# A change to a kernel

A Trainium2 kernel in raw Bass. Each change is traced through the code before it is run; then its result is given, and at the end why.

## The inputs

From the reference program:

~~~python
kernel_name = 'mk_flamingo_gated_d1_seqx_r4_35ea8f'
~~~

The reference program's inputs, by name, type and shape:

~~~text
x: float32 [2, 512, 1024]
ctx_4096: float32 [2, 1024, 1024]
g_xattn: float32 [1]
g_ffn: float32 [1]
L0_xattn_x1_scale: float32 [1]
L0_xattn_x1_zp: float32 [1]
L0_xattn_x2_scale: float32 [1]
L0_xattn_x2_zp: float32 [1]
L0_ffn_W: float32 [1024, 1024]
L0_ffn_b: float32 [1024]
L0_ffn_A: float32 [8, 16, 1024]
L0_ffn_B: float32 [8, 1024, 16]
L0_ffn_router_W: float32 [8, 1024]
L0_ffn_router_b: float32 [8]
~~~

## The kernel

This version passes the check below.

~~~python
from contextlib import ExitStack
import concourse.bass as bass
from concourse import mybir
P = 128
F32 = mybir.dt.float32
F32R = mybir.dt.float32r
F16 = mybir.dt.float16
U8 = mybir.dt.uint8
ALU = mybir.AluOpType
ACT = mybir.ActivationFunctionType
AX_X = mybir.AxisListType.X
LN_EPS = 1e-5
Q_MID = 128
Q_START = 34 + 144 + 1
LORA_SCALING = 2.0
S1, Z1, S2, Z2, GX, GF = range(6)
def gated_block(nc, x, ctx, scalars, w_t, a_t, b_t, bias, router_t, router_b, out):
    B, S, D = x.shape
    O = w_t.shape[1]
    ER = a_t.shape[1]
    E = router_t.shape[1]
    R = ER // E
    K = D // P
    TB = S // P
    T = B * TB
    NH = O // 512
    HB = K // NH
    Q_ROWS = S - 1 - Q_START
    XS = T - 1
    assert (P, ER, NH, TB, B) == (128, 128, 2, 4, 2) and D == O
    q_cols = [(max(Q_START - j * P, 0), min(S - 1 - j * P, P)) for j in range(TB)]
    q_tiles = [j for j in range(TB) if q_cols[j][1] > q_cols[j][0]]
    with ExitStack() as stack:
        def sb(name, shape, dt=F32):
            return stack.enter_context(nc.sbuf_tensor(name, shape, dt))
        def ps(name, shape, dt=F32):
            return stack.enter_context(nc.psum_tensor(name, shape, dt))
        def sem(name):
            return stack.enter_context(nc.semaphore(name))
        x_sb = sb("x_sb", [P, XS, D])
        raw = sb("raw", [P, 4, 1024])
        ctx_u8 = sb("ctx_u8", [P, 2, D], U8)
        ctx_q = sb("ctx_q", [P, K, D], F16)
        ctx_colsum = sb("ctx_colsum", [P, D], F16)
        xq_u8 = sb("xq_u8", [P, D], U8)
        xq_rows = sb("xq_rows", [P, D], F16)
        xq_t = sb("xq_t", [P, TB, K, P], F16)
        corr = sb("corr", [P, D])
        w_hi = sb("w_hi", [P, K, O], F32R)
        w_lo = sb("w_lo", [P, K, O], F32R)
        a_hi = sb("a_hi", [P, K, ER], F32R)
        a_lo = sb("a_lo", [P, K, ER], F32R)
        b_hi = sb("b_hi", [P, O], F32R)
        b_lo = sb("b_lo", [P, O], F32R)
        xhat = sb("xhat", [P, D])
        xt_hi = sb("xt_hi", [P, TB, K, P], F32R)
        xt_lo = sb("xt_lo", [P, TB, K, P], F32R)
        t_hi = sb("t_hi", [P, S], F32R)
        t_lo = sb("t_lo", [P, S], F32R)
        gbias = sb("gbias", [P, O])
        router_sb = sb("router_sb", [P, K, E])
        rb_sb = sb("rb_sb", [1, E])
        ident16 = sb("ident16", [P, P], F16)
        ident32 = sb("ident32", [P, P])
        ones16 = sb("ones16", [P, P], F16)
        one32 = sb("one32", [1, 1])
        neg_half = sb("neg_half", [P, 1])
        mid_neg = sb("mid_neg", [P, 1])
        par = sb("par", [P, 6])
        inv_s = sb("inv_s", [P, 2])
        inv_in = sb("inv_in", [P, 2])
        neg_inv = sb("neg_inv", [P, 1])
        th = sb("th", [P, 2])
        gain = sb("gain", [P, 4])
        gtmp = sb("gtmp", [P, 1])
        dz = sb("dz", [P, 2])
        stats = sb("stats", [P, 2 * T, NH, 6])
        mv = sb("mv", [P, 2 * T, 2])
        var_eps = sb("var_eps", [P, 2 * T])
        rstd = sb("rstd", [P, 2 * T])
        q_scale = sb("q_scale", [P, T])
        q_mean = sb("q_mean", [P, T])
        q_bias = sb("q_bias", [P, T])
        row_sum = sb("row_sum", [P, T])
        row_corr = sb("row_corr", [P, T])
        q_part = sb("q_part", [P, len(q_tiles), K])
        q_sum = sb("q_sum", [P, K])
        z_row = sb("z_row", [1, E])
        z_nmax = sb("z_nmax", [1, 1])
        z_exp = sb("z_exp", [1, E])
        z_tot = sb("z_tot", [1, 1])
        z_inv = sb("z_inv", [1, 1])
        route_row = sb("route_row", [1, ER])
        route = sb("route", [P, 1])
        acc = [[ps(f"acc{s}{n}", [P, 512]) for n in range(NH)] for s in range(2)]
        tr = [ps(f"tr{h}", [P, 512]) for h in range(2)]
        t_ps = ps("t_ps", [P, 512])
        misc = ps("misc", [P, 512])
        logits_ps = misc[0:1, 0:E]
        route_ps = misc[:, 64:65]
        x_in = [sem(f"x_in{t}") for t in range(T)]
        raw_in = [sem(f"raw_in{s}") for s in range(4)]
        par_in = sem("par_in")
        bias_in = sem("bias_in")
        router_in = sem("router_in")
        rb_in = sem("rb_in")
        out_done = sem("out_done")
        ident_set = sem("ident_set")
        consts_set = sem("consts_set")
        inv_ready = sem("inv_ready")
        th_ready = sem("th_ready")
        gsteps = sem("gsteps")
        stats_done = sem("stats_done")
        mv_done = sem("mv_done")
        var_ready = sem("var_ready")
        rstd_ready = sem("rstd_ready")
        coef_step = sem("coef_step")
        coef_ready = sem("coef_ready")
        xq_u8_ready = sem("xq_u8_ready")
        xq_rows_ready = sem("xq_rows_ready")
        xq_tr = sem("xq_tr")
        xq_t_ready = sem("xq_t_ready")
        ctx_u8_ready = sem("ctx_u8_ready")
        ctx_q_ready = sem("ctx_q_ready")
        colsum_done = sem("colsum_done")
        c_ps = sem("c_ps")
        corr_ready = sem("corr_ready")
        row_corr_ready = sem("row_corr_ready")
        x_corrected = sem("x_corrected")
        p1_done = sem("p1_done")
        x1_done = sem("x1_done")
        xhat_ready = sem("xhat_ready")
        xt_ps = sem("xt_ps")
        xt_hi_ready = sem("xt_hi_ready")
        xt_lo_ready = sem("xt_lo_ready")
        w_hi_ready = sem("w_hi_ready")
        w_lo_done = sem("w_lo_done")
        w_lo_dve = sem("w_lo_dve")
        gbias_ready = sem("gbias_ready")
        xb_ready = sem("xb_ready")
        tt_ps = sem("tt_ps")
        q_ready = sem("q_ready")
        logits_done = sem("logits_done")
        z_ready = sem("z_ready")
        nmax_ready = sem("nmax_ready")
        exp_ready = sem("exp_ready")
        z_inv_ready = sem("z_inv_ready")
        route_row_ready = sem("route_row_ready")
        route_done = sem("route_done")
        route_ready = sem("route_ready")
        t_hi_ready = sem("t_hi_ready")
        t_lo_ready = sem("t_lo_ready")
        p2_done = sem("p2_done")
        final_done = sem("final_done")
        halfk = K // 2
        w_view = w_t.rearrange("(k p) o -> p k o", p=P)
        a_view = a_t.rearrange("(k p) r -> p k r", p=P)
        a_pieces = [(a_view[:, h * halfk:(h + 1) * halfk, :], a_hi[:, h * halfk:(h + 1) * halfk, :],
                     a_lo[:, h * halfk:(h + 1) * halfk, :]) for h in range(2)]
        pieces = [(w_view[:, 2 * kk:2 * kk + 2, n * 512:(n + 1) * 512],
                   w_hi[:, 2 * kk:2 * kk + 2, n * 512:(n + 1) * 512],
                   w_lo[:, 2 * kk:2 * kk + 2, n * 512:(n + 1) * 512])
                  for n in range(NH) for kk in range(K // 2)]
        pieces += a_pieces
        pieces += [(b_t[:, n * 512:(n + 1) * 512], b_hi[:, n * 512:(n + 1) * 512],
                    b_lo[:, n * 512:(n + 1) * 512]) for n in range(NH)]
        NPIECES = len(pieces)
        W_HALF = K // 2
        W_PIECES = NH * W_HALF
        BY_DVE = (6,)
        def use_of_ctx(c):
            return c if c < K else c + NPIECES
        def use_of_piece(i):
            return K + i
        def raw_piece(i):
            u = use_of_piece(i) % 4
            src = pieces[i][0]
            if len(src.shape) == 3:
                m = src.shape[1]
                return raw[:, u, 0:m * src.shape[2]].rearrange("p (m n) -> p m n", m=m)
            return raw[:, u, 0:src.shape[1]]
        def wait_low(eng, i):
            eng.wait_ge(w_lo_done, len([m for m in range(i + 1) if m not in BY_DVE]))
            if [m for m in BY_DVE if m <= i]:
                eng.wait_ge(w_lo_dve, len([m for m in BY_DVE if m <= i]))
        block = stack.enter_context(nc.Block())
        @block.sync
        def _(sp):
            def load_x(t):
                sp.dma_start(x_sb[:, t % XS, :], x[t // TB, (t % TB) * P:(t % TB + 1) * P, :]).then_inc(x_in[t], 16)
            def load_ctx(c):
                u = use_of_ctx(c)
                if K > c >= 4:
                    sp.wait_ge(ctx_u8_ready, c - 3)
                if c >= K:
                    if c - K < 4:
                        wait_low(sp, NPIECES - 4 + c - K)
                    else:
                        sp.wait_ge(ctx_u8_ready, c - 3)
                sp.dma_start(raw[:, u % 4, :], ctx[c // K, (c % K) * P:(c % K + 1) * P, :]).then_inc(raw_in[u % 4], 16)
            def load_piece(i):
                if i < 4:
                    sp.wait_ge(ctx_u8_ready, K - 3 + i)
                else:
                    wait_low(sp, i - 4)
                sp.dma_start(raw_piece(i), pieces[i][0]).then_inc(raw_in[use_of_piece(i) % 4], 16)
            sp.dma_start(par[:, :], scalars.broadcast_to([P, 6])).then_inc(par_in, 16)
            load_x(0)
            load_ctx(0)
            load_x(1)
            for c in range(1, 5):
                load_ctx(c)
            load_x(2)
            for c in range(5, 7):
                load_ctx(c)
            load_x(3)
            load_ctx(7)
            for i in range(NPIECES):
                load_piece(i)
                if i == W_PIECES:
                    sp.dma_start(router_sb[:, :, :], router_t.rearrange("(k p) e -> p k e", p=P)).then_inc(router_in, 16)
                    sp.dma_start(rb_sb[:, :], router_b).then_inc(rb_in, 16)
                    sp.dma_start(gbias[:, :], bias.broadcast_to([P, O])).then_inc(bias_in, 16)
            for t in range(TB, XS):
                load_x(t)
            for c in range(K, B * K):
                load_ctx(c)
            def store(t):
                for n in range(NH):
                    sp.wait_ge(final_done, NH * t + n + 1)
                    sl = slice(n * 512, (n + 1) * 512)
                    sp.dma_start(out[t // TB, (t % TB) * P:(t % TB + 1) * P, sl],
                                 x_sb[:, t % XS, sl]).then_inc(out_done, 16)
            store(0)
            sp.wait_ge(out_done, 16 * NH)
            load_x(XS)
            for t in range(1, T):
                store(t)
            sp.wait_ge(out_done, 16 * NH * T)
        @block.gpsimd
        def _(pool):
            nc.gpsimd.memset(neg_half[:, :], -0.5).then_inc(consts_set, 1)
            nc.gpsimd.memset(mid_neg[:, :], -float(Q_MID)).then_inc(consts_set, 1)
            nc.gpsimd.memset(ident16[:, :], 0.0).then_inc(ident_set, 1)
            nc.gpsimd.memset(ident32[:, :], 0.0).then_inc(ident_set, 1)
            nc.gpsimd.memset(ones16[:, :], 1.0).then_inc(consts_set, 1)
            nc.gpsimd.memset(one32[:, :], 1.0).then_inc(consts_set, 1)
            pool.wait_ge(ident_set, 2)
            for m in (ident16, ident32):
                nc.gpsimd.affine_select(out=m[:, :], in_=m[:, :], compare_op=ALU.not_equal, fill=1.0, base=0,
                                        pattern=[[-1, P]], channel_multiplier=1).then_inc(ident_set, 1)
            pool.wait_ge(consts_set, 1)
            def rsqrt(i, n):
                pool.wait_ge(var_ready, n + 1)
                nc.gpsimd.tensor_tensor(rstd[:, i:i + 1], var_eps[:, i:i + 1], neg_half[:, :],
                                        ALU.pow).then_inc(rstd_ready, 1)
            def piece_low(i):
                u = use_of_piece(i)
                pool.wait_ge(w_hi_ready, i + 1)
                pool.wait_ge(raw_in[u % 4], 16 * (u // 4 + 1))
                nc.gpsimd.tensor_tensor(pieces[i][2], raw_piece(i), pieces[i][1].bitcast(F32),
                                        ALU.subtract).then_inc(w_lo_done, 1)
            def add_bias(t):
                pool.wait_ge(xhat_ready, t + 1)
                nc.gpsimd.tensor_tensor(x_sb[:, t % XS, :], x_sb[:, t % XS, :], gbias[:, :], ALU.add).then_inc(xb_ready, 1)
            for n in range(TB):
                rsqrt(n, n)
            piece_low(0)
            rsqrt(T + 0, TB)
            piece_low(1)
            piece_low(2)
            rsqrt(T + 1, TB + 1)
            piece_low(3)
            piece_low(4)
            piece_low(5)
            rsqrt(T + 2, TB + 2)
            piece_low(7)
            rsqrt(T + 3, TB + 3)
            rsqrt(TB, T)
            for i in range(W_PIECES, NPIECES):
                piece_low(i)
            pool.wait_ge(gbias_ready, 1)
            add_bias(0)
            for n in (1, 2):
                rsqrt(TB + n, T + n)
            add_bias(1)
            add_bias(2)
            rsqrt(TB + 3, T + 3)
            add_bias(3)
            for t in range(TB, T):
                rsqrt(T + t, T + t)
                add_bias(t)
        @block.scalar
        def _(act):
            def quantise_x(t):
                act.wait_ge(coef_ready, t + 1)
                act.wait_ge(x_in[t], 16)
                if t >= 1:
                    act.wait_ge(xq_rows_ready, t)
                nc.scalar.activation(xq_u8[:, :], x_sb[:, t % XS, :], ACT.Identity, bias=q_bias[:, t:t + 1],
                                     scale=q_scale[:, t:t + 1]).then_inc(xq_u8_ready, 1)
                act.wait_ge(xq_u8_ready, t + 1)
                if t >= 1:
                    act.wait_ge(xq_tr, t)
                nc.scalar.activation(xq_rows[:, :], xq_u8[:, :], ACT.Identity, bias=mid_neg[:, :],
                                     accum_out=row_sum[:, t:t + 1]).then_inc(xq_rows_ready, 1)
            def quantise_ctx(c):
                u = use_of_ctx(c)
                act.wait_ge(raw_in[u % 4], 16 * (u // 4 + 1))
                if c >= 2:
                    act.wait_ge(ctx_q_ready, c - 1)
                nc.scalar.activation(ctx_u8[:, c % 2, :], raw[:, u % 4, :], ACT.Identity, bias=par[:, Z2:Z2 + 1],
                                     scale=inv_s[:, 1:2]).then_inc(ctx_u8_ready, 1)
            def piece_high(i):
                u = use_of_piece(i)
                act.wait_ge(raw_in[u % 4], 16 * (u // 4 + 1))
                nc.scalar.activation(pieces[i][1], raw_piece(i), ACT.Copy).then_inc(w_hi_ready, 1)
            def xt_high(t):
                for h in range(2):
                    act.wait_ge(xt_ps, 2 * t + h + 1)
                    nc.scalar.activation(xt_hi[:, t % TB, h * HB:(h + 1) * HB, :],
                                         tr[h][:, :].rearrange("p (k r) -> p k r", r=P),
                                         ACT.Copy).then_inc(xt_hi_ready, 1)
            def correction(b):
                for n in range(NH):
                    act.wait_ge(c_ps, NH * b + n + 1)
                    if n == 0 and b:
                        act.wait_ge(x_corrected, TB * b)
                    nc.scalar.activation(corr[:, n * 512:(n + 1) * 512], (misc, t_ps)[n][:, :], ACT.Copy,
                                         scale=gain[:, 1:2]).then_inc(corr_ready, 1)
            def scaled_bias():
                act.wait_ge(bias_in, 16)
                act.wait_ge(th_ready, 1)
                nc.scalar.activation(gbias[:, :], gbias[:, :], ACT.Copy, scale=th[:, 1:2]).then_inc(gbias_ready, 1)
            def router_exp(b):
                act.wait_ge(nmax_ready, b + 1)
                nc.scalar.activation(z_exp[:, :], z_row[:, :], ACT.Exp, bias=z_nmax[:, :],
                                     accum_out=z_tot[:, :]).then_inc(exp_ready, 1)
            act.wait_ge(par_in, 16)
            nc.scalar.activation(th[:, :], par[:, GX:GF + 1], ACT.Tanh).then_inc(th_ready, 1)
            act.wait_ge(inv_ready, 1)
            act.wait_ge(consts_set, 2)
            quantise_ctx(0)
            quantise_x(0)
            quantise_x(1)
            for c in range(1, K):
                quantise_ctx(c)
            quantise_x(2)
            act.wait_ge(gsteps, 6)
            correction(0)
            piece_high(0)
            quantise_x(3)
            for i in range(1, 4):
                piece_high(i)
            xt_high(0)
            piece_high(4)
            piece_high(5)
            xt_high(1)
            piece_high(6)
            piece_high(7)
            xt_high(2)
            for i in range(W_PIECES, NPIECES):
                piece_high(i)
            xt_high(3)
            scaled_bias()
            quantise_x(4)
            quantise_ctx(K)
            quantise_ctx(K + 1)
            router_exp(0)
            for c in range(K + 2, K + 4):
                quantise_ctx(c)
            quantise_x(5)
            for c in range(K + 4, 2 * K):
                quantise_ctx(c)
            quantise_x(6)
            correction(1)
            quantise_x(7)
            for t in range(TB, T):
                xt_high(t)
            router_exp(1)
        @block.vector
        def _(dve):
            def statistics(i, t, n):
                for h in range(NH):
                    nc.vector.bn_stats(stats[:, i, h, :], x_sb[:, t % XS, h * 512:(h + 1) * 512]).then_inc(stats_done, 1)
                dve.wait_ge(stats_done, NH * (n + 1))
                nc.vector.bn_aggr(mv[:, i, :], stats[:, i, :, :].rearrange("p h s -> p (h s)")).then_inc(mv_done, 1)
                dve.wait_ge(mv_done, n + 1)
                nc.vector.tensor_scalar(var_eps[:, i:i + 1], mv[:, i, 1:2], LN_EPS, None,
                                        ALU.add).then_inc(var_ready, 1)
            def ln1_stats(t, n):
                dve.wait_ge(x_in[t], 16)
                statistics(t, t, n)
            def ln1_coef(t, n):
                dve.wait_ge(rstd_ready, n + 1)
                nc.vector.tensor_scalar(q_scale[:, t:t + 1], rstd[:, t:t + 1], inv_s[:, 0:1], None, ALU.mult)
                nc.vector.tensor_scalar(q_mean[:, t:t + 1], rstd[:, t:t + 1], mv[:, t, 0:1], neg_inv[:, :],
                                        ALU.mult, ALU.mult).then_inc(coef_step, 1)
                dve.wait_ge(coef_step, t + 1)
                nc.vector.tensor_scalar(q_bias[:, t:t + 1], q_mean[:, t:t + 1], par[:, Z1:Z1 + 1], None,
                                        ALU.add).then_inc(coef_ready, 1)
            def transposed_xq(t):
                dve.wait_ge(xq_tr, t + 1)
                nc.vector.tensor_copy(xq_t[:, t % TB, :, :],
                                      tr[t % 2][:, :].bitcast(F16).rearrange("p (k r) -> p k r", r=P)
                                      ).then_inc(xq_t_ready, 1)
            def centre_ctx(c):
                k, b = c % K, c // K
                dve.wait_ge(ctx_u8_ready, c + 1)
                if k == 0 and b:
                    dve.wait_ge(p1_done, TB * b)
                nc.vector.tensor_scalar(ctx_q[:, k, :], ctx_u8[:, c % 2, :], -float(Q_MID), None,
                                        ALU.add).then_inc(ctx_q_ready, 1)
            def sum_ctx(c):
                k, b = c % K, c // K
                if k == 0:
                    return
                dve.wait_ge(ctx_q_ready, c + 1)
                if k == 1 and b:
                    dve.wait_ge(c_ps, NH * b)
                if k >= 2:
                    dve.wait_ge(colsum_done, (K - 1) * b + k - 1)
                nc.vector.tensor_tensor(ctx_colsum[:, :], ctx_q[:, 0, :] if k == 1 else ctx_colsum[:, :],
                                        ctx_q[:, k, :], ALU.add).then_inc(colsum_done, 1)
            def correct_x(t):
                dve.wait_ge(xq_rows_ready, t + 1)
                nc.vector.tensor_scalar(row_corr[:, t:t + 1], row_sum[:, t:t + 1], gain[:, 2:3], gain[:, 3:4],
                                        ALU.mult, ALU.add).then_inc(row_corr_ready, 1)
                dve.wait_ge(row_corr_ready, t + 1)
                dve.wait_ge(corr_ready, NH * (t // TB + 1))
                if t < TB:
                    dve.wait_ge(x1_done, NH * (t + 1))
                nc.vector.scalar_tensor_tensor(out=x_sb[:, t % XS, :], in0=x_sb[:, t % XS, :],
                                               scalar=row_corr[:, t:t + 1], in1=corr[:, :], op0=ALU.add,
                                               op1=ALU.add).then_inc(x_corrected, 1)
            def attention_out(t):
                if t < TB:
                    dve.wait_ge(xq_rows_ready, t + 1)
                else:
                    dve.wait_ge(x_corrected, t + 1)
                dve.wait_ge(p1_done, t + 1)
                for n in range(NH):
                    sl = x_sb[:, t % XS, n * 512:(n + 1) * 512]
                    nc.vector.scalar_tensor_tensor(out=sl, in0=acc[t % 2][n][:, :], scalar=gain[:, 0:1], in1=sl,
                                                   op0=ALU.mult, op1=ALU.add).then_inc(x1_done, 1)
            def ln2_stats(t, n):
                dve.wait_ge(x1_done, NH * (t + 1))
                dve.wait_ge(x_corrected, t + 1)
                statistics(T + t, t, n)
            def ln2_norm(t, n):
                dve.wait_ge(rstd_ready, n + 1)
                if t >= 1:
                    dve.wait_ge(xt_ps, 2 * t)
                nc.vector.tensor_scalar(xhat[:, :], x_sb[:, t % XS, :], mv[:, T + t, 0:1], rstd[:, T + t:T + t + 1],
                                        ALU.subtract, ALU.mult).then_inc(xhat_ready, 1)
            def xt_low(t):
                j = t % TB
                for h in range(2):
                    dve.wait_ge(xt_hi_ready, 2 * t + h + 1)
                    if j in q_tiles:
                        lo, hi = q_cols[j]
                        nc.vector.reduce_sum(q_part[:, q_tiles.index(j), h * HB:(h + 1) * HB],
                                             tr[h][:, :].rearrange("p (k r) -> p k r", r=P)[:, :, lo:hi], AX_X)
                    nc.vector.tensor_tensor(xt_lo[:, j, h * HB:(h + 1) * HB, :],
                                            tr[h][:, :].rearrange("p (k r) -> p k r", r=P),
                                            xt_hi[:, j, h * HB:(h + 1) * HB, :].bitcast(F32),
                                            ALU.subtract).then_inc(xt_lo_ready, 1)
            def query(b):
                dve.wait_ge(xt_lo_ready, 2 * TB * (b + 1))
                nc.vector.reduce_sum(q_sum[:, :], q_part[:, :, :].rearrange("p j k -> p k j"),
                                     AX_X).then_inc(q_ready, 1)
            def softmax(b):
                dve.wait_ge(logits_done, b + 1)
                if b == 0:
                    dve.wait_ge(rb_in, 16)
                nc.vector.scalar_tensor_tensor(out=z_row[:, :], in0=logits_ps, scalar=1.0 / Q_ROWS, in1=rb_sb[:, :],
                                               op0=ALU.mult, op1=ALU.add).then_inc(z_ready, 1)
                dve.wait_ge(z_ready, 2 * b + 1)
                nc.vector.reduce_max(z_nmax[:, :], z_row[:, :], AX_X).then_inc(z_ready, 1)
                dve.wait_ge(z_ready, 2 * b + 2)
                nc.vector.tensor_scalar(z_nmax[:, :], z_nmax[:, :], -1.0, None, ALU.mult).then_inc(nmax_ready, 1)
                dve.wait_ge(exp_ready, b + 1)
                nc.vector.reciprocal(z_inv[:, :], z_tot[:, :]).then_inc(z_inv_ready, 1)
                dve.wait_ge(z_inv_ready, b + 1)
                nc.vector.tensor_scalar(route_row[:, :].rearrange("p (e r) -> p e r", r=R),
                                        z_exp[:, :].unsqueeze(2).to_broadcast([1, E, R]),
                                        z_inv[:, :], LORA_SCALING, ALU.mult, ALU.mult).then_inc(route_row_ready, 1)
            def routed_t(b):
                dve.wait_ge(route_done, b + 1)
                nc.vector.tensor_copy(route[:, :], route_ps).then_inc(route_ready, 1)
                dve.wait_ge(route_ready, b + 1)
                dve.wait_ge(tt_ps, b + 1)
                nc.vector.tensor_scalar(t_hi[:, :], t_ps[:, :], route[:, :], None, ALU.mult).then_inc(t_hi_ready, 1)
                dve.wait_ge(t_hi_ready, b + 1)
                nc.vector.scalar_tensor_tensor(out=t_lo[:, :], in0=t_ps[:, :], scalar=route[:, :],
                                               in1=t_hi[:, :].bitcast(F32), op0=ALU.mult,
                                               op1=ALU.subtract).then_inc(t_lo_ready, 1)
            def final(t):
                dve.wait_ge(xb_ready, t + 1)
                for n in range(NH):
                    dve.wait_ge(p2_done, NH * t + n + 1)
                    sl = x_sb[:, t % XS, n * 512:(n + 1) * 512]
                    nc.vector.scalar_tensor_tensor(out=sl, in0=acc[t % 2][n][:, :], scalar=th[:, 1:2], in1=sl,
                                                   op0=ALU.mult, op1=ALU.add).then_inc(final_done, 1)
            def piece_low(i):
                u = use_of_piece(i)
                dve.wait_ge(w_hi_ready, i + 1)
                dve.wait_ge(raw_in[u % 4], 16 * (u // 4 + 1))
                nc.vector.tensor_tensor(pieces[i][2], raw_piece(i), pieces[i][1].bitcast(F32),
                                        ALU.subtract).then_inc(w_lo_dve, 1)
            dve.wait_ge(par_in, 16)
            nc.vector.tensor_copy(inv_in[:, :], par[:, 0:4:2]).then_inc(gsteps, 1)
            dve.wait_ge(gsteps, 1)
            nc.vector.reciprocal(inv_s[:, :], inv_in[:, :]).then_inc(inv_ready, 1)
            nc.vector.tensor_scalar(dz[:, :], par[:, 1:4:2], -1.0, float(Q_MID), ALU.mult, ALU.add).then_inc(gsteps, 1)
            dve.wait_ge(inv_ready, 1)
            nc.vector.tensor_scalar(neg_inv[:, :], inv_s[:, 0:1], -1.0, None, ALU.mult).then_inc(gsteps, 1)
            dve.wait_ge(gsteps, 3)
            ln1_stats(0, 0)
            ln1_coef(0, 0)
            ln1_stats(1, 1)
            ln1_coef(1, 1)
            dve.wait_ge(th_ready, 1)
            nc.vector.tensor_scalar(gain[:, 0:1], par[:, S1:S1 + 1], par[:, S2:S2 + 1], th[:, 0:1],
                                    ALU.mult, ALU.mult).then_inc(gsteps, 1)
            dve.wait_ge(gsteps, 4)
            nc.vector.tensor_scalar(gain[:, 1:3], dz[:, :], gain[:, 0:1], None, ALU.mult).then_inc(gsteps, 1)
            dve.wait_ge(gsteps, 5)
            nc.vector.tensor_scalar(gain[:, 3:4], gain[:, 1:2], dz[:, 1:2], float(D), ALU.mult,
                                    ALU.mult).then_inc(gsteps, 1)
            centre_ctx(0)
            transposed_xq(0)
            transposed_xq(1)
            centre_ctx(1)
            sum_ctx(1)
            centre_ctx(2)
            sum_ctx(2)
            ln1_stats(2, 2)
            centre_ctx(3)
            ln1_coef(2, 2)
            sum_ctx(3)
            centre_ctx(4)
            sum_ctx(4)
            centre_ctx(5)
            sum_ctx(5)
            ln1_stats(3, 3)
            centre_ctx(6)
            ln1_coef(3, 3)
            sum_ctx(6)
            centre_ctx(7)
            sum_ctx(7)
            transposed_xq(2)
            attention_out(0)
            attention_out(1)
            transposed_xq(3)
            correct_x(0)
            ln2_stats(0, 4)
            correct_x(1)
            ln2_norm(0, 4)
            attention_out(2)
            ln2_stats(1, 5)
            xt_low(0)
            ln2_norm(1, 5)
            attention_out(3)
            correct_x(2)
            ln2_stats(2, 6)
            xt_low(1)
            correct_x(3)
            ln2_norm(2, 6)
            piece_low(6)
            ln2_stats(3, 7)
            xt_low(2)
            ln2_norm(3, 7)
            ln1_stats(4, 8)
            ln1_coef(4, 8)
            xt_low(3)
            query(0)
            centre_ctx(8)
            centre_ctx(9)
            sum_ctx(9)
            softmax(0)
            routed_t(0)
            final(0)
            ln1_stats(5, 9)
            ln1_coef(5, 9)
            ln1_stats(6, 10)
            ln1_coef(6, 10)
            final(1)
            for c in range(K + 2, K + 6):
                centre_ctx(c)
                sum_ctx(c)
            transposed_xq(4)
            ln1_stats(7, 11)
            ln1_coef(7, 11)
            final(2)
            for c in range(K + 6, K + 8):
                centre_ctx(c)
                sum_ctx(c)
            transposed_xq(5)
            transposed_xq(6)
            correct_x(4)
            correct_x(5)
            final(3)
            transposed_xq(7)
            correct_x(6)
            correct_x(7)
            attention_out(4)
            ln2_stats(4, 12)
            attention_out(5)
            ln2_norm(4, 12)
            ln2_stats(5, 13)
            xt_low(4)
            attention_out(6)
            ln2_norm(5, 13)
            ln2_stats(6, 14)
            xt_low(5)
            attention_out(7)
            ln2_norm(6, 14)
            ln2_stats(7, 15)
            xt_low(6)
            ln2_norm(7, 15)
            xt_low(7)
            query(1)
            softmax(1)
            routed_t(1)
            for t in range(TB, T):
                final(t)
        @block.tensor
        def _(pe):
            def transpose_xq(t):
                pe.wait_ge(xq_rows_ready, t + 1)
                if t >= 2:
                    pe.wait_ge(xq_t_ready, t - 1)
                if t >= TB:
                    pe.wait_ge(xt_lo_ready, 2 * TB)
                view = tr[t % 2][:, :].bitcast(F16)
                for k in range(K):
                    last = nc.tensor.transpose(view[:, k * P:(k + 1) * P], xq_rows[:, k * P:(k + 1) * P],
                                               ident16[:, :])
                last.then_inc(xq_tr, 1)
            def acc_free(t, second):
                j = t % TB
                if j >= 2:
                    if second:
                        pe.wait_ge(final_done, NH * (t - 1))
                    else:
                        pe.wait_ge(x1_done, NH * (t - 1))
                elif second:
                    pe.wait_ge(x1_done, NH * (t + 3))
                elif t >= TB:
                    pe.wait_ge(final_done, NH * (t - 1))
            def attend(tiles, at_half=None):
                for t in tiles:
                    pe.wait_ge(xq_t_ready, t + 1)
                    acc_free(t, False)
                for k in range(K):
                    pe.wait_ge(ctx_q_ready, K * (tiles[0] // TB) + k + 1)
                    for t in tiles:
                        for n in range(NH):
                            last = nc.tensor.matmul(acc[t % 2][n][:, :], xq_t[:, t % TB, k, :],
                                                    ctx_q[:, k, n * 512:(n + 1) * 512],
                                                    start=(k == 0), stop=(k == K - 1))
                        if k == K - 1:
                            last.then_inc(p1_done, 1)
                    if at_half and k == K - 3:
                        at_half()
            def column_sums(b):
                pe.wait_ge(colsum_done, (K - 1) * (b + 1))
                if b:
                    pe.wait_ge(t_lo_ready, b)
                for n in range(NH):
                    nc.tensor.matmul((misc, t_ps)[n][:, :], ones16[:, :], ctx_colsum[:, n * 512:(n + 1) * 512],
                                     start=True, stop=True).then_inc(c_ps, 1)
            def transpose_xhat(t):
                pe.wait_ge(xhat_ready, t + 1)
                pe.wait_ge(xq_t_ready, TB * (t // TB + 1))
                for h in range(2):
                    if t >= 1:
                        pe.wait_ge(xt_lo_ready, 2 * (t - 1) + h + 1)
                    for i in range(HB):
                        k = h * HB + i
                        last = nc.tensor.transpose(tr[h][:, i * P:(i + 1) * P], xhat[:, k * P:(k + 1) * P],
                                                   ident32[:, :])
                    last.then_inc(xt_ps, 1)
            def split_product(dst, lhs_hi, lhs_lo, rhs_hi, rhs_lo, first, last):
                nc.tensor.matmul(dst, lhs_hi, rhs_hi, start=first, stop=False)
                nc.tensor.matmul(dst, lhs_hi, rhs_lo, start=False, stop=False)
                return nc.tensor.matmul(dst, lhs_lo, rhs_hi, start=False, stop=last)
            def base(t, n, ks):
                if n == 0 and ks[0] == 0:
                    pe.wait_ge(xt_lo_ready, 2 * (t + 1))
                    acc_free(t, True)
                for k in ks:
                    if t == 0 and k % 2 == 0:
                        wait_low(pe, n * W_HALF + k // 2)
                    split_product(acc[t % 2][n][:, :], xt_hi[:, t % TB, k, :], xt_lo[:, t % TB, k, :],
                                  w_hi[:, k, n * 512:(n + 1) * 512], w_lo[:, k, n * 512:(n + 1) * 512],
                                  k == 0, False)
            def lora_down(b):
                pe.wait_ge(xt_lo_ready, 2 * TB * (b + 1))
                wait_low(pe, W_PIECES + 1)
                pe.wait_ge(corr_ready, NH * (b + 1))
                for k in range(K):
                    last = split_product(t_ps[:, :].rearrange("p (j r) -> p j r", r=P),
                                         a_hi[:, k, :], a_lo[:, k, :],
                                         xt_hi[:, :, k, :], xt_lo[:, :, k, :], k == 0, k == K - 1)
                last.then_inc(tt_ps, 1)
            def router(b):
                pe.wait_ge(q_ready, b + 1)
                pe.wait_ge(corr_ready, NH * (b + 1))
                if b == 0:
                    pe.wait_ge(router_in, 16)
                for k in range(K):
                    last = nc.tensor.matmul(logits_ps, q_sum[:, k:k + 1], router_sb[:, k, :],
                                            start=(k == 0), stop=(k == K - 1))
                last.then_inc(logits_done, 1)
            def route_column(b):
                pe.wait_ge(route_row_ready, b + 1)
                nc.tensor.matmul(route_ps, route_row[:, :], one32[:, :], start=True, stop=True).then_inc(route_done, 1)
            def lora_up(t, n):
                j = t % TB
                pe.wait_ge(t_lo_ready, t // TB + 1)
                if t == 0:
                    wait_low(pe, NPIECES - 1)
                split_product(acc[t % 2][n][:, :], t_hi[:, j * P:(j + 1) * P], t_lo[:, j * P:(j + 1) * P],
                              b_hi[:, n * 512:(n + 1) * 512], b_lo[:, n * 512:(n + 1) * 512],
                              False, True).then_inc(p2_done, 1)
            ALLK = list(range(K))
            pe.wait_ge(consts_set, 4)
            pe.wait_ge(ident_set, 4)
            for b in range(B):
                t = b * TB
                if b == 0:
                    transpose_xq(0)
                    transpose_xq(1)
                    attend([0, 1], at_half=lambda: transpose_xq(2))
                    column_sums(0)
                    transpose_xq(3)
                else:
                    attend([t])
                    attend([t + 1])
                attend([t + 2])
                transpose_xhat(t)
                attend([t + 3])
                base(t, 0, ALLK)
                base(t, 1, ALLK[:4])
                transpose_xhat(t + 1)
                base(t, 1, ALLK[4:])
                base(t + 1, 0, ALLK[:4])
                transpose_xhat(t + 2)
                base(t + 1, 0, ALLK[4:])
                base(t + 1, 1, ALLK[:1])
                transpose_xhat(t + 3)
                base(t + 1, 1, ALLK[1:3])
                router(b)
                lora_down(b)
                route_column(b)
                base(t + 1, 1, ALLK[3:])
                lora_up(t, 0)
                lora_up(t, 1)
                lora_up(t + 1, 0)
                lora_up(t + 1, 1)
                for j in (2, 3):
                    for n in range(NH):
                        base(t + j, n, ALLK)
                        lora_up(t + j, n)
                        if b == 0 and n == 0:
                            transpose_xq(2 + j)
                        if b == 0 and j == 3:
                            if n == 0:
                                column_sums(1)
                                transpose_xq(6)
                            else:
                                transpose_xq(7)
_IN = ["x", "ctx", "scalars", "w_t", "a_t", "b_t", "bias", "router_t", "router_b"]
def kernel(x, ctx_4096, g_xattn, g_ffn, L0_xattn_x1_scale, L0_xattn_x1_zp, L0_xattn_x2_scale, L0_xattn_x2_zp,
           L0_ffn_W, L0_ffn_b, L0_ffn_A, L0_ffn_B, L0_ffn_router_W, L0_ffn_router_b):
    import numpy as np
    import concourse.bacc as bacc
    from concourse.bass_utils import run_bass_kernel_spmd
    x, ctx_4096, W, A, Bm = (np.asarray(v) for v in (x, ctx_4096, L0_ffn_W, L0_ffn_A, L0_ffn_B))
    O, D = W.shape
    E, R, _ = A.shape
    arrays = {
        "x": x,
        "ctx": ctx_4096,
        "scalars": np.concatenate([np.asarray(v).reshape(1, 1) for v in (
            L0_xattn_x1_scale, L0_xattn_x1_zp, L0_xattn_x2_scale, L0_xattn_x2_zp, g_xattn, g_ffn)], axis=1),
        "w_t": np.ascontiguousarray(W.T),
        "a_t": np.ascontiguousarray(A.reshape(E * R, D).T),
        "b_t": np.ascontiguousarray(Bm.transpose(0, 2, 1).reshape(E * R, O)),
        "bias": np.asarray(L0_ffn_b).reshape(1, O),
        "router_t": np.ascontiguousarray(np.asarray(L0_ffn_router_W).T),
        "router_b": np.asarray(L0_ffn_router_b).reshape(1, E),
    }
    nc = bacc.Bacc("TRN2", target_bir_lowering=False, num_devices=1)
    f32 = mybir.dt.float32
    args = [nc.dram_tensor(n, arrays[n].shape, f32, kind="ExternalInput").ap() for n in _IN]
    out = nc.dram_tensor("out", x.shape, f32, kind="ExternalOutput").ap()
    gated_block(nc, *args, out)
    r = run_bass_kernel_spmd(nc, [arrays], core_ids=[0])
    return r.results[0]["out"]
~~~

## The check

Each version is built for the chip and then run in the instruction-level simulator with its race detector on. The run must end, and the outputs must be finite and agree with the reference within bounds. A version can fail by a data race, a semaphore race, a deadlock, NaN or inf, wrong values, a read of memory that it has not written, or a refusal by the build. The simulator fills memory that was never written with NaN and refuses most reads of bytes that still belong to an earlier tile.

## Change 1, to the kernel above

~~~diff
--- before.py
+++ after.py
@@ -167,7 +167,7 @@
         NPIECES = len(pieces)
         W_HALF = K // 2
         W_PIECES = NH * W_HALF
-        BY_DVE = (6,)
+        BY_DVE = (3, 6)
         def use_of_ctx(c):
             return c if c < K else c + NPIECES
         def use_of_piece(i):
@@ -208,21 +208,22 @@
             load_x(0)
             load_ctx(0)
             load_x(1)
-            for c in range(1, 5):
+            for c in range(1, 4):
                 load_ctx(c)
             load_x(2)
-            for c in range(5, 7):
+            for c in range(4, 6):
                 load_ctx(c)
             load_x(3)
-            load_ctx(7)
+            for c in range(6, K):
+                load_ctx(c)
             for i in range(NPIECES):
                 load_piece(i)
+                if 4 <= i < 4 + XS - TB:
+                    load_x(TB + i - 4)
                 if i == W_PIECES:
                     sp.dma_start(router_sb[:, :, :], router_t.rearrange("(k p) e -> p k e", p=P)).then_inc(router_in, 16)
                     sp.dma_start(rb_sb[:, :], router_b).then_inc(rb_in, 16)
                     sp.dma_start(gbias[:, :], bias.broadcast_to([P, O])).then_inc(bias_in, 16)
-            for t in range(TB, XS):
-                load_x(t)
             for c in range(K, B * K):
                 load_ctx(c)
             def store(t):
@@ -266,27 +267,28 @@
             for n in range(TB):
                 rsqrt(n, n)
             piece_low(0)
+            piece_low(1)
             rsqrt(T + 0, TB)
-            piece_low(1)
             piece_low(2)
+            piece_low(4)
             rsqrt(T + 1, TB + 1)
-            piece_low(3)
-            piece_low(4)
             piece_low(5)
+            piece_low(7)
             rsqrt(T + 2, TB + 2)
-            piece_low(7)
+            piece_low(W_PIECES)
+            piece_low(W_PIECES + 1)
             rsqrt(T + 3, TB + 3)
+            for i in range(W_PIECES + 2, NPIECES):
+                piece_low(i)
             rsqrt(TB, T)
-            for i in range(W_PIECES, NPIECES):
-                piece_low(i)
+            rsqrt(TB + 1, T + 1)
             pool.wait_ge(gbias_ready, 1)
             add_bias(0)
-            for n in (1, 2):
-                rsqrt(TB + n, T + n)
             add_bias(1)
+            rsqrt(TB + 2, T + 2)
             add_bias(2)
+            add_bias(3)
             rsqrt(TB + 3, T + 3)
-            add_bias(3)
             for t in range(TB, T):
                 rsqrt(T + t, T + t)
                 add_bias(t)
@@ -343,13 +345,15 @@
             quantise_ctx(0)
             quantise_x(0)
             quantise_x(1)
-            for c in range(1, K):
+            for c in range(1, 5):
                 quantise_ctx(c)
             quantise_x(2)
+            for c in range(5, K):
+                quantise_ctx(c)
+            quantise_x(3)
+            piece_high(0)
             act.wait_ge(gsteps, 6)
             correction(0)
-            piece_high(0)
-            quantise_x(3)
             for i in range(1, 4):
                 piece_high(i)
             xt_high(0)
@@ -358,23 +362,24 @@
             xt_high(1)
             piece_high(6)
             piece_high(7)
+            piece_high(8)
             xt_high(2)
-            for i in range(W_PIECES, NPIECES):
+            for i in range(W_PIECES + 1, NPIECES):
                 piece_high(i)
+            scaled_bias()
             xt_high(3)
-            scaled_bias()
             quantise_x(4)
             quantise_ctx(K)
             quantise_ctx(K + 1)
             router_exp(0)
-            for c in range(K + 2, K + 4):
-                quantise_ctx(c)
             quantise_x(5)
-            for c in range(K + 4, 2 * K):
+            for c in range(K + 2, K + 6):
                 quantise_ctx(c)
             quantise_x(6)
+            for c in range(K + 6, 2 * K):
+                quantise_ctx(c)
+            quantise_x(7)
             correction(1)
-            quantise_x(7)
             for t in range(TB, T):
                 xt_high(t)
             router_exp(1)
@@ -542,68 +547,72 @@
             centre_ctx(4)
             sum_ctx(4)
             centre_ctx(5)
-            sum_ctx(5)
             ln1_stats(3, 3)
             centre_ctx(6)
             ln1_coef(3, 3)
+            transposed_xq(2)
+            sum_ctx(5)
             sum_ctx(6)
             centre_ctx(7)
             sum_ctx(7)
-            transposed_xq(2)
             attention_out(0)
             attention_out(1)
-            transposed_xq(3)
             correct_x(0)
             ln2_stats(0, 4)
+            transposed_xq(3)
             correct_x(1)
             ln2_norm(0, 4)
+            ln2_stats(1, 5)
             attention_out(2)
-            ln2_stats(1, 5)
             xt_low(0)
             ln2_norm(1, 5)
+            correct_x(2)
+            piece_low(3)
+            ln2_stats(2, 6)
             attention_out(3)
-            correct_x(2)
-            ln2_stats(2, 6)
             xt_low(1)
-            correct_x(3)
             ln2_norm(2, 6)
             piece_low(6)
+            correct_x(3)
             ln2_stats(3, 7)
             xt_low(2)
             ln2_norm(3, 7)
             ln1_stats(4, 8)
-            ln1_coef(4, 8)
+            ln1_stats(5, 9)
             xt_low(3)
             query(0)
+            ln1_coef(4, 8)
+            ln1_coef(5, 9)
             centre_ctx(8)
             centre_ctx(9)
             sum_ctx(9)
             softmax(0)
             routed_t(0)
+            transposed_xq(4)
+            ln1_stats(6, 10)
             final(0)
-            ln1_stats(5, 9)
-            ln1_coef(5, 9)
-            ln1_stats(6, 10)
+            final(1)
             ln1_coef(6, 10)
-            final(1)
-            for c in range(K + 2, K + 6):
+            for c in range(K + 2, K + 4):
                 centre_ctx(c)
                 sum_ctx(c)
-            transposed_xq(4)
+            transposed_xq(5)
+            for c in range(K + 4, K + 6):
+                centre_ctx(c)
+                sum_ctx(c)
+            for c in range(K + 6, K + 8):
+                centre_ctx(c)
+                sum_ctx(c)
+            transposed_xq(6)
             ln1_stats(7, 11)
             ln1_coef(7, 11)
             final(2)
-            for c in range(K + 6, K + 8):
-                centre_ctx(c)
-                sum_ctx(c)
-            transposed_xq(5)
-            transposed_xq(6)
             correct_x(4)
+            transposed_xq(7)
             correct_x(5)
-            final(3)
-            transposed_xq(7)
             correct_x(6)
             correct_x(7)
+            final(3)
             attention_out(4)
             ln2_stats(4, 12)
             attention_out(5)
@@ -735,27 +744,28 @@
                     transpose_xq(1)
                     attend([0, 1], at_half=lambda: transpose_xq(2))
                     column_sums(0)
+                    attend([t + 2])
                     transpose_xq(3)
                 else:
                     attend([t])
                     attend([t + 1])
-                attend([t + 2])
+                    attend([t + 2])
+                attend([t + 3])
                 transpose_xhat(t)
-                attend([t + 3])
                 base(t, 0, ALLK)
-                base(t, 1, ALLK[:4])
                 transpose_xhat(t + 1)
-                base(t, 1, ALLK[4:])
+                base(t, 1, ALLK)
                 base(t + 1, 0, ALLK[:4])
                 transpose_xhat(t + 2)
                 base(t + 1, 0, ALLK[4:])
-                base(t + 1, 1, ALLK[:1])
+                base(t + 1, 1, ALLK[:6])
                 transpose_xhat(t + 3)
-                base(t + 1, 1, ALLK[1:3])
+                base(t + 1, 1, ALLK[6:])
+                lora_down(b)
                 router(b)
-                lora_down(b)
+                if b == 0:
+                    transpose_xq(4)
                 route_column(b)
-                base(t + 1, 1, ALLK[3:])
                 lora_up(t, 0)
                 lora_up(t, 1)
                 lora_up(t + 1, 0)
@@ -764,14 +774,13 @@
                     for n in range(NH):
                         base(t + j, n, ALLK)
                         lora_up(t + j, n)
-                        if b == 0 and n == 0:
-                            transpose_xq(2 + j)
-                        if b == 0 and j == 3:
-                            if n == 0:
-                                column_sums(1)
-                                transpose_xq(6)
-                            else:
-                                transpose_xq(7)
+                        if b == 0 and (j, n) == (2, 0):
+                            transpose_xq(5)
+                        if b == 0 and (j, n) == (3, 0):
+                            transpose_xq(6)
+                            column_sums(1)
+                        if b == 0 and (j, n) == (3, 1):
+                            transpose_xq(7)
 _IN = ["x", "ctx", "scalars", "w_t", "a_t", "b_t", "bias", "router_t", "router_b"]
 def kernel(x, ctx_4096, g_xattn, g_ffn, L0_xattn_x1_scale, L0_xattn_x1_zp, L0_xattn_x2_scale, L0_xattn_x2_zp,
            L0_ffn_W, L0_ffn_b, L0_ffn_A, L0_ffn_B, L0_ffn_router_W, L0_ffn_router_b):
~~~

### Trace

1. Hunks in order.
- `BY_DVE = (3, 6)`: who forms the low part of piece 3; touches `w_lo_done`, `w_lo_dve`.
- SP: x2, x3 load one ctx earlier; x4..x6 load after pieces 4..6.
- Pool: pieces and rsqrt interleaved differently; `rsqrt(TB+1)` precedes `add_bias(0)`.
- ACT: `quantise_x(2)`, `(3)`, `piece_high(0)` precede `correction(0)`; `piece_high(8)` precedes `xt_high(2)`; `scaled_bias` precedes `xt_high(3)`; `correction(1)` follows `quantise_x(7)`.
- DVE: many moves, `piece_low(3)` added.
- PE: `attend` of tiles 2 and 3 precedes `transpose_xhat(0)`; base splits move; `lora_down` precedes `router`; `transpose_xq(4..7)` move.

2. Do the split counts still name the right pieces? Pool runs 0,1,2,4,5,7,8,9,10,11. `wait_low(3)` asks done 3, dve 1; `wait_low(4)` asks done 4, dve 1; `wait_low(7)` asks 6 and 2; `wait_low(9)` asks 8 and 2; `wait_low(11)` asks 10 and 2. Each Pool prefix matches, and DVE runs 3 then 6. DVE `piece_low(3)` waits `w_hi_ready` 4 and, with u=11, `raw_in[3]` 48. Load 7 refills that slot only after `wait_low(3)`. All operands are SBUF.

3. SP loop: XS=7, so i=4,5,6 load tiles 4,5,6 into untouched slots. Tile 7 still waits for store 0 through `out_done`. Ctx 4 waits u8 1, ctx 7 waits 4, piece 0 waits 5; quantise order supplies these.

4. Can the opening jam? ACT `quantise_x(2)` needs coef 3; DVE reaches `ln1_coef(2,2)` after `centre_ctx(3)`, and ACT has made ctx 1..4. ACT ctx 5..7 need `ctx_q_ready` 4,5,6; DVE does centre 4 and 5 before stats 3, and centre 6 needs only ctx 6. `quantise_x(3)` needs `xq_tr` 3: PE issues `transpose_xq(2)` at k=5, needing ctx_q 6 and rows 3, both earlier. DVE `transposed_xq(2)` now sits after centre 6, so its wait is met. The sums then reach 7, column sums run, and `correction(0)` proceeds.

5. `transpose_xq(3)` follows `attend([2])`, which needs `xq_t_ready` 3 and x1 2: both come from DVE before `transposed_xq(3)`. `correct_x(0)` before it needs corr 2, made by column sums that precede `attend([2])`. `attend([3])` needs x1 4 and xq_t 4. No cycle.

6. Was an order on `gain[:, 3:4]` lost? `correct_x(0)` reads it before its corr wait, and formerly followed `transposed_xq(3)`. The write incs gsteps to 6 on DVE; subsequently `centre_ctx` and `sum_ctx` run, with DVE waiting `ctx_q_ready`. Those completions belong to later instructions of the DVE queue, which the Trainium skill's PSUM page calls strict FIFO; its vector page says an intervening op removes the stale read. The kernel relies on the same completion relation for `q_scale` (no increment of its own). The wait `dve.wait_ge(ctx_q_ready, c + 1)` closes it.

7. The tight chain Pool–ACT–PE–DVE. `rsqrt(T+0,4)` follows pieces 0,1, made by ACT directly after correction 0. DVE norm 0 gives xhat 1, PE transposes into `tr` once xq_t is 4, ACT `xt_high(0)` then piece 4. Pool piece 4 then `rsqrt(T+1,5)`; its var 6 comes from `ln2_stats(1,5)`, already before `xt_low(0)`. DVE norm 1 then passes. PE is in `base(0,0)`, wanting `wait_low(3)`; DVE comes to `correct_x(2)` and `piece_low(3)` without needing PE beyond p1 and xt_ps 2. Pieces 1..3 high were before `xt_high(0)`. It opens.

8. Next turn: PE transposes xhat 1, ACT does `xt_high(1)`, pieces 6, 7 (load 7 needs dve 1, present). Pool pieces 5, 7, then `rsqrt(T+2,6)` with var 7 from `ln2_stats(2,6)`, whose x1 6 and x_corrected 3 exist. DVE `attention_out(3)`, `xt_low(1)`, norm 2, `piece_low(6)`; PE `base(0,1)` wants `wait_low(7)`, now met. `base(1,0)` wants xt_lo 4, x1 8: met.

9. ACT `piece_high(8)` before `xt_high(2)`: load 8 waits `wait_low(4)`, met. Pool pieces 8, 9 precede `rsqrt(T+3,7)`; piece 9 high follows `xt_high(2)`, which needs xhat 3 from norm 2, earlier. Loads 10, 11 wait `wait_low(6)` and `(7)`, met. Pool 10, 11, then `rsqrt(TB,8)`, `(TB+1,9)`: stats 8 and 9 precede `xt_low(3)`. Pool stage indices 4..11 match the DVE statistics order.

10. `lora_down(0)` before `router(0)`: `t_ps` versus `misc`, both after corr 2; it needs xt_lo 8 and `wait_low(9)`. `transpose_xq(4)` needs rows 5; ACT `quantise_x(4)` precedes `router_exp(0)` and needs coef 5, which DVE makes before ctx 8. It also waits `xt_lo_ready` 8, covering ACT and DVE reads of `tr[0]`. DVE `routed_t(0)` therefore gets `route_column`. Tile 4 overwrites `xq_t` slot 0 after `centre_ctx(8)` waited p1 4.

11. `ln1_coef(6,10)` needs Pool `add_bias(0)`, `(1)`, then rsqrt 10; xhat 2 and var 11 exist. `transpose_xq(5)` sits after tile (2,0), needing final_done 2; rows 6 need xq_tr 5. `transposed_xq(5)` then lets ctx 12..15 go; ACT `quantise_x(6)` needs xq_tr 6, coef 7. `transpose_xq(6)` needs xq_t 5, then `column_sums(1)` needs colsum 14 and t_lo 1: DVE completes the sums before `transposed_xq(6)`. Old reads of `misc` and `t_ps` end before t_lo.

12. Tile 7: stats 11 needs store 0 and its load; SP first finishes ctx 15, needing u8 12. rsqrt 11 follows `add_bias(3)`, xhat 4 present. ACT `quantise_x(7)` does not need corr; `correction(1)` then serves `correct_x(4)`. `transposed_xq(7)` needs PE `base(3,1)`, which depends on final 1, not final 3. So final 3 may come late; `attend([5])` waits final_done 8 and DVE reaches final 3 before `attention_out(4)`.

13. Batch 1: attend 6 wants x1 10, attend 7 wants x1 12; DVE gives `attention_out(4)`, `(5)` before `xt_low(4)`. `base(4,0)` wants x1 14, given after `xt_low(4)`; `base(5,0)` wants xt_lo 12 and x1 16, given after `xt_low(5)`. `lora_down(1)`, `router(1)` wait corr 4. From the PE, norms 6 and 7 need only earlier transposes. The last tiles drain normally; p2, x1, final and x_corrected keep tile order.

14. Weighing: no cycle, lost PSUM guard or count mismatch was found. The riskiest new access is DVE `piece_low(3)` on `raw` slot 3, closed by `dve.wait_ge(w_hi_ready, i + 1)`, the raw wait, and `wait_low(sp, i - 4)` before reuse. The gain read of step 6 is the residual doubt. The forecast is a pass.

Verdict before the run: it passes the check (chance of passing: 88 in 100).

### Result

The version passed the check.

## Why change 1 passed

A near version deadlocked:

~~~text
DeadlockException: Deadlock detected!
simulate(): machine quiescent with 25 timeline(s) still parked — deadlock:
  core 0 I-182: parked on SemWait { wait: SyncWait { sync_type: semaphore, id: 124, ant_name: Some("var_ready"), wait_mode: sem_ge_imm, wait_value: Some(4), wait_reg: None }, receive_overhead_ns: 35 }
  core 0 I-300: parked on SemWait { wait: SyncWait { sync_type: semaphore, id: 133, ant_name: Some("ctx_q_ready"), wait_mode: sem_ge_imm, wait_value: Some(6), wait_reg: None }, receive_overhead_ns: 8 }
[cut]
~~~

From that version to this one:

~~~diff
--- before.py
+++ after.py
@@ -547,9 +547,9 @@
             centre_ctx(4)
             sum_ctx(4)
-            transposed_xq(2)
             centre_ctx(5)
             ln1_stats(3, 3)
             centre_ctx(6)
             ln1_coef(3, 3)
+            transposed_xq(2)
             sum_ctx(5)
             sum_ctx(6)
~~~

The easiest place to break was `transposed_xq(2)` among the DVE's centring calls. `attend([0, 1], at_half=lambda: transpose_xq(2))` issues that transpose at `k == K - 3`, which is k=5 with K=8, after `pe.wait_ge(ctx_q_ready, ... + k + 1)`, that is 6. The sixth increment comes from `centre_ctx(5)`. `dve.wait_ge(xq_tr, t + 1)` asks for 3, the increment that transpose gives.

The near version put `transposed_xq(2)` before `centre_ctx(5)`. The DVE then waited for the PE's transpose while the PE waited for the DVE's sixth centring. The message prints I-300 on `ctx_q_ready` 6. Both the PE at k=5 and ACT in `quantise_ctx(7)` wait for that count; the message names no engine, and a number so soon after Pool's I-182 points to ACT, whose code follows Pool's, so the PE's wait is likely in the cut part. Either way it shows that the sixth centring never came. It also prints I-182 on `var_ready` 4: Pool's fourth `rsqrt`, fed by `ln1_stats(3, 3)`, which the DVE never reaches. The DVE's own wait is in the cut part and is likely `xq_tr` 3.

Here `centre_ctx(5)` and `centre_ctx(6)` come first, so the PE passes k=5. `ln1_coef(3, 3)` also precedes the call, and it does not need the transpose: ctx 5 and 6 follow `quantise_x(2)` on ACT, whose needs are `coef_ready` 3, `x_in[2]` 16, `xq_rows_ready` 2 and `xq_tr` 2. The rule, an in-order queue blocked on a semaphore whose producer waits on that queue, follows from the code and the message.

The trace in hindsight. The forecast was right. Step 4 decided it: "PE issues `transpose_xq(2)` at k=5, needing ctx_q 6", with `transposed_xq(2)` placed after centre 6.

Step 7 is false in "pieces 0,1, made by ACT directly after correction 0": `piece_high(0)` now stands before `correction(0)`, and only pieces 1 to 3 follow it directly. Step 1 is false in "`transpose_xq(4..7)` move": number 7 still runs after tile (3, 1), so only 4, 5 and 6 change place. Neither touches the outcome.

The pass settles, for the simulator, the gain doubt left by steps 6 and 14. On the chip that order is not run; the Trainium skill's vector page says one intervening DVE op removes the stale read. The counts of steps 2, 3 and 8 to 13 recount correctly.

To carry over. When a consumer's wait is moved earlier on an in-order queue, find where the producing engine issues that work, including inside a callback at a loop's middle trip, and check that every count it needs by then from this queue, directly or through other engines, comes ahead of the moved wait.
